# A change to a kernel

A Trainium2 kernel in raw Bass. Each change is traced through the code before it is run; then its result is given, and at the end why.

## The inputs

The reference program's inputs, by name, type and shape:

~~~text
x: float32 [32, 32, 512]
itok_B_0_15: int32 [32]
itok_B_8_3872: int32 [32]
L0_cond_weights: float32 [16, 32, 32]
L0_ffn_router_w: float32 [512, 16]
L0_ffn_router_b: float32 [16]
L0_ffn_router_bias: float32 [16]
L0_ffn_ew1: float32 [16, 512, 128]
L0_ffn_eb1: float32 [16, 128]
L0_ffn_ew2: float32 [16, 512, 128]
L0_ffn_eb2: float32 [16, 128]
L0_ffn_ew3: float32 [16, 128, 512]
L0_ffn_eb3: float32 [16, 512]
L0_ffn_sw1: float32 [512, 256]
L0_ffn_sb1: float32 [256]
L0_ffn_sw2: float32 [512, 256]
L0_ffn_sb2: float32 [256]
L0_ffn_sw3: float32 [256, 512]
L0_ffn_sb3: float32 [512]
L1_cond_log_dt: float32 [32]
L1_cond_C: float32 [32, 64, 2]
L1_cond_log_A_real: float32 [32, 64]
L1_cond_A_imag: float32 [32, 64]
L1_cond_D: float32 [32]
L1_ffn_gate_w: float32 [512, 8]
L1_ffn_up_w: float32 [512, 1024]
L1_ffn_down_w: float32 [1024, 512]
L1_ffn_fc1_w: float32 [512, 256]
L1_ffn_fc2_w: float32 [256, 512]
L1_ffn_expert_w: float32 [256, 256]
L1_ffn_ln_gamma: float32 [512]
L1_ffn_ln_beta: float32 [512]
~~~

## The kernel

This version passes the check below. Parts that the changes do not touch are left out, as marked.

~~~python
import math
from contextlib import ExitStack
import concourse.bass as bass
import numpy as np
from concourse import mybir
F32 = mybir.dt.float32
F32R = mybir.dt.float32r
I32 = mybir.dt.int32
U32 = mybir.dt.uint32
ALU = mybir.AluOpType
ACT = mybir.ActivationFunctionType
AX = mybir.AxisListType
P = 128
# ... lines 14 to 20 left out
def adaln_ffn_program(nc, x, cond, length, cond_w, router_w, router_b, router_bias, ew1, eb1, ew2, eb2, ew3, eb3,
                      sw1, sb1, sw2, sb2, sw3, sb3, log_dt, c_param, log_a_real, a_imag, d_param,
                      gate_w, up_w, down_w, fc1_w, fc2_w, expert_w, ln_gamma, ln_beta, out):
    B, C, T = x.shape
    N = B * C
    NT = N // P
    KC = T // P
    BT = P // C
    HALF = N // 2
    TH = NT // 2
    E, _, INTER = ew1.shape
    SH = sw1.shape[1] // INTER
    G = SH + E
    K = 2
    NB = (K * N - E) // P + E
    NSLOT = 32
    NG = 4
    INT1 = up_w.shape[1]
    JC = INT1 // P
    LAT = fc1_w.shape[1]
    LC = LAT // P
# ... lines 42 to 44 left out
    LJ = T // LI
    NL = 2 * LI + LJ + 2
# ... lines 47 to 52 stand in the diff
    bsplit = nc.dram_tensor("bsplit", [E, 2, 2 * P], F32R).ap()
    kpad = nc.dram_tensor("kpad", [C, PAD], F32).ap()
# ... lines 55 to 57 left out
        at = cursor[0]
        cursor[0] += size
        return [at]
    def at(reg, name, shape, dt=F32):
        width = int(np.prod(shape[1:])) * 4
        t = nc.alloc_sbuf_tensor_at(name, shape, dt, offset=reg[0])
        reg[0] += (width + 31) // 32 * 32
        return t
    main = region(3 * NT * T * 4)
    acc = at(main, "acc", [P, NT, T])
# ... lines 68 to 71 left out
    toep = at(toep_reg, "toep", [P, TS, T])
    exp_at = cursor[0]
    exp_reg = region((6 * WCOLS + 8 * HALF) * 4)
    wraw = at(exp_reg, "wraw", [P, 2, WCOLS])
    whi = at(exp_reg, "whi", [P, 2, WCOLS], F32R)
    wlo = at(exp_reg, "wlo", [P, 2, WCOLS], F32R)
    silu = at(exp_reg, "silu", [P, 2, HALF])
    hid = at(exp_reg, "hid", [P, 2, HALF])
    hidh = at(exp_reg, "hidh", [P, 2, HALF], F32R)
    hidl = at(exp_reg, "hidl", [P, 2, HALF], F32R)
    raw_at = cursor[0]
    raw_reg = region(2 * KC * INT1 * 4)
    upraw = at(raw_reg, "upraw", [P, KC, INT1])
    dnraw = at(raw_reg, "dnraw", [P, JC, T])
# ... lines 86 to 94 left out
    tri = at(r, "tri", [P, P])
    ones = at(r, "ones", [P, P])
# ... lines 97 to 107 left out
    uph = at(r, "uph", [P, KC, INT1], F32R)
    upl = at(r, "upl", [P, KC, INT1], F32R)
    u_t = at(r, "u_t", [P, C, KC, B])
# ... lines 111 to 123 stand in the diff
    r = [raw_at]
# ... lines 125 to 129 left out
    rank = at(r, "rank", [P, NT, E])
    tot = at(r, "tot", [P, NT, E])
    pre = at(r, "pre", [P, NT, E])
    assert r[0] <= raw_at + NT * P * 4
    r = [raw_at + KC * INT1 * 4]
    hotp = at(r, "hotp", [P, K * NT, P], F32R)
    hotb = at(r, "hotb", [P, K * NT, NSLOT], F32R)
# ... lines 137 to 142 stand in the diff
    bsil = at(r, "bsil", [P, 2, P])
# ... lines 144 to 149 left out
    yg = at(r, "yg", [P, 4, T])
# ... lines 151 to 163 left out
    r = [exp_at + 2 * KC * INT1 * 4 + N * KC * 4]
    sq = at(r, "sq", [P, 2, HALF])
    small = [cursor[0]]
# ... lines 167 to 174 stand in the diff
    bet = at(r, "bet", [P, T])
    b3m = at(small, "b3m", [G, T])
    fcraw = at(small, "fcraw", [P, KC, LAT])
    fc2raw = at(small, "fc2raw", [P, LC, T])
    ewt = at(small, "ewt", [P, LC, LAT])
# ... lines 180 to 186 left out
    b12 = at(small, "b12", [P, 2, G])
# ... lines 188 to 198 left out
    gk = at(small, "gk", [P, K, NT])
    sloti = at(small, "sloti", [P, K, NT], I32)
    tokx = at(small, "tokx", [P, NSLOT], I32)
# ... lines 202 to 210 left out
    spar = at(small, "spar", [P, 4, C])
    sdt = at(small, "sdt", [P, C])
    sw = at(small, "sw", [P, 14, C])
    dimh = at(small, "dimh", [P, C], F32R)
# ... lines 215 to 229 left out
    bank = [nc.alloc_psum_tensor(f"bank{i}", [P, 512], F32) for i in range(8)]
    ctx = ExitStack()
# ... lines 232 to 245 stand in the diff
    out_sem = sem("out_sem")
    IDENT, TRI, PLACES, ORDER = range(1, 5)
    const_ok = sem("const_ok")
    mixr_done, xst_ok, msk_ok, rank_done, rank_ok, hot_ok, tok_done, tok_ok, eji_ok, bex_ok = (
        sem(s) for s in ("mixr_done", "xst_ok", "msk_ok", "rank_done", "rank_ok", "hot_ok",
                         "tok_done", "tok_ok", "eji_ok", "bex_ok"))
    bexl_ok = sem("bexl_ok")
    bx_done, bxh_ok, bxl_ok, w12h_ok, w12l_ok, w3h_ok, w3l_ok, bh_done, bsil_ok, bhid_ok, bt_done, bhh_ok, bhl_ok = (
        sem(s) for s in ("bx_done", "bxh_ok", "bxl_ok", "w12h_ok", "w12l_ok", "w3h_ok", "w3l_ok", "bh_done",
                         "bsil_ok", "bhid_ok", "bt_done", "bhh_ok", "bhl_ok"))
    by_done, yout_ok, comb_ok = sem("by_done"), sem("yout_ok"), sem("comb_ok")
# ... lines 257 to 264 stand in the diff
        "soft_in", "soft_out", "gates_ok", "gt_done", "gt_ok", "b3_done", "b3_added"))
    exps_ok, angle_ok, trig_ok, lhs_ok, k_done, kout_ok, mask_ok = (sem(s) for s in (
        "exps_ok", "angle_ok", "trig_ok", "lhs_ok", "k_done", "kout_ok", "mask_ok"))
    cpart_ok, lenf_ok, stage_ok, b3z_ok = (sem(s) for s in (
        "cpart_ok", "lenf_ok", "stage_ok", "b3z_ok"))
    dimh_ok, rden_ok, dim_ok = (sem(s) for s in ("dimh_ok", "rden_ok", "dim_ok"))
    arev_ok, b12_ok, ewt_ok = sem("arev_ok"), sem("b12_ok"), sem("ewt_ok")
    xt_done, u_ok, conv_done, y_ok, yh_ok, yl_ok, uph_ok, upl_ok = (sem(s) for s in (
# ... lines 273 to 279 left out
    std_ok, nmr_ok, norm_ok, fin_ok = (sem(s) for s in ("std_ok", "nmr_ok", "norm_ok", "fin_ok"))
    def wait(eng, s, v):
        if isinstance(v, int) and v <= 0:
            return
        eng.wait_ge(s, v)
    def f(ap):
# ... lines 286 to 297 stand in the diff
            pe.matmul(dst, lh, rh, start=(k == 0), stop=False, **kw)
            pe.matmul(dst, lh, rl, start=False, stop=False, **kw)
            mm = pe.matmul(dst, ll, rh, start=False, stop=(k == n_k - 1), **kw)
        return mm
# ... lines 302 to 354 stand in the diff
        wait(sp, out_sem, 16 * NT)
    @block.gpsimd
    def _(pool):
        steps = [0]
        def link(ins):
            steps[0] += 1
            ins.then_inc(pool_step, 1)
            pool.wait_ge(pool_step, steps[0])
# ... lines 363 to 420 left out
        def angle_step(n):
            if n == 0:
                link(pool.tensor_tensor(decay[:, :, :], cols(w[DRE]), heads(lvals[:, :]), ALU.mult))
            elif n == 1:
                link(pool.tensor_tensor(turns[:, :, :], cols(w[DIM]), heads(lturn[:, :]), ALU.mult))
            elif n == 2:
                link(pool.tensor_tensor(turns[:, :, :], turns[:, :, :], heads(shq[:, :]), ALU.add))
            elif n == 3:
                link(pool.tensor_scalar(turns[:, :, :], turns[:, :, :], MAGIC, None, ALU.add))
            elif n == 4:
                link(pool.tensor_scalar(turns[:, :, :], turns[:, :, :], -MAGIC, None, ALU.add))
            elif n == 5:
                link(pool.tensor_tensor(angle[:, :, :], cols(f(dimh[:, :])), heads(lvals[:, :]), ALU.mult))
            elif n == 6:
                link(pool.tensor_scalar(term[:, :, :], turns[:, :, :], PI_1, None, ALU.mult))
            elif n == 7:
                link(pool.tensor_tensor(angle[:, :, :], angle[:, :, :], term[:, :, :], ALU.subtract))
            elif n == 8:
                link(pool.tensor_scalar(term[:, :, :], turns[:, :, :], PI_2, None, ALU.mult))
            elif n == 9:
                link(pool.tensor_tensor(angle[:, :, :], angle[:, :, :], term[:, :, :], ALU.subtract))
            elif n == 10:
                link(pool.tensor_tensor(term[:, :, :], cols(w[DLO]), heads(lvals[:, :]), ALU.mult))
            elif n == 11:
                link(pool.tensor_tensor(angle[:, :, :], angle[:, :, :], term[:, :, :], ALU.add))
            elif n == 12:
                link(pool.tensor_tensor(angle[:, :, :], angle[:, :, :], heads(shr[:, :]), ALU.add))
# ... lines 448 to 454 stand in the diff
            wait(pool, bx_done, j - 1)
            pool.indirect_dma_start(xg[:, j % 2, :], None, xrow,
                                    bass.IndirectOffsetOnAxis(ap=tokx[:, j:j + 1].bitcast(U32), axis=0))\
                .then_inc(xg_in[j % 2], 16)
# ... lines 459 to 473 stand in the diff
        link(pool.tensor_tensor(w[X1], ei, spar[:, 1, :], ALU.mult))
# ... lines 475 to 477 left out
        link(pool.tensor_tensor(w[X1], w[NR], spar[:, 1, :], ALU.mult))
        link(pool.tensor_tensor(w[X2], ei, w[EA], ALU.mult))
# ... lines 480 to 487 stand in the diff
            link(pool.tensor_tensor(w[X1], w[X1], w[X2], op))
# ... lines 489 to 506 stand in the diff
            i, k = n // K, n % K
            wait(pool, comb_ok, n - 3)
# ... lines 509 to 527 stand in the diff
            pool.tensor_tensor(acc[:, i, :], acc[:, i, :], bet[:, :], ALU.add).then_inc(resid_ok, 1)
        for j in range(JC):
            pool.wait_ge(dnh_ok, j + 1)
            pool.tensor_tensor(dnl[:, j, :], dnraw[:, j, :], f(dnh[:, j, :]), ALU.subtract).then_inc(dnl_ok, 1)
        pool.wait_ge(fch_ok, 1)
        pool.tensor_tensor(fcl[:, :, :], fcraw[:, :, :], f(fch[:, :, :]), ALU.subtract).then_inc(fcl_ok, 1)
    @block.scalar
    def _(act):
# ... lines 536 to 563 left out
        act.activation(sw[:, 1, :], sdt[:, :], ACT.Exp).then_inc(exps_ok, 1)
        for i in range(NT):
            wait(act, mixr_done, i + 1)
            wait(act, xrow_out[i % 2], 16 * (i // 2))
            act.activation(xstage[:, i % 2, :], bank[(2 * i + 1) % 8][:, :], ACT.Copy).then_inc(xst_ok, 1)
            wait(act, xst_ok, i + 1)
            act.dma_start(xrow[i * P:(i + 1) * P, :], xstage[:, i % 2, :]).then_inc(xrow_out[i % 2], 16)
# ... lines 571 to 610 stand in the diff
            act.activation(xth[:, par, :, :], bank[par][:, :].rearrange("p (k n) -> p k n", k=KC), ACT.Copy)\
                .then_inc(bxh_ok, 1)
        def y_out(n, par, m):
# ... lines 614 to 646 stand in the diff
                act.activation(decay[:, :, :], decay[:, :, :], ACT.Exp, scale=-1.0).then_inc(trig_ok, 1)
            if n == 1:
                for j in range(2):
                    wait(act, k_done, j + 1)
# ... lines 651 to 667 stand in the diff
            act.activation(arev[:, i % 2, :], acc[:, i, ::-1], ACT.Copy).then_inc(arev_ok, 1)
        wait(act, up_in, 16)
        for k in range(KC):
            act.activation(uph[:, k, :], upraw[:, k, :], ACT.Copy).then_inc(uph_ok, 1)
        for g in range(C // 4):
            wait(act, y_ok, g + 1)
            act.activation(ah[:, :, :].rearrange("p k (b h) -> p h k b", h=C)[:, 4 * g:4 * g + 4],
                           ycv[:, g % 2, :, :].rearrange("p h (k b) -> p h k b", k=KC), ACT.Copy).then_inc(yh_ok, 1)
        wait(act, conv_done, C)
# ... lines 677 to 713 left out
    def _(dve):
        steps = [0]
        def link(ins):
            steps[0] += 1
            ins.then_inc(vec_step, 1)
            dve.wait_ge(vec_step, steps[0])
        tt = dve.tensor_tensor
# ... lines 721 to 735 left out
        tt(rwl[:, :, :], rwraw[:, :, :], f(rwh[:, :, :]), ALU.subtract).then_inc(rw_ok, 1)
        for i in range(NT):
# ... lines 738 to 747 stand in the diff
            return ap.unsqueeze(1).broadcast_to([P, NT, n])
# ... lines 749 to 775 left out
# ... lines 776 to 783 stand in the diff
        dve.tensor_copy(b12[:, :, :], bank[1][:, 0:2 * G].rearrange("p (k g) -> p k g", k=2)).then_inc(b12_ok, 1)
        dve.wait_ge(b12_ok, 1)
        def add_y(uy, i):
            tile = uy % 2 * TH + i
# ... lines 788 to 814 stand in the diff
        for i in range(1, NT):
            link(tt(pre[:, i, :], pre[:, i - 1, :], tot[:, i - 1, :], ALU.add))
# ... lines 817 to 847 left out
        tt(hotp[:, :, :], pairs(srem[:, :, :], P), prow[:, :].unsqueeze(1).broadcast_to([P, K * NT, P]), ALU.is_equal)\
            .then_inc(hot_ok, 1)
        link(tt(hott[:, :, :], pairs(sblk[:, :, :], NSLOT),
                prow[:, 0:NSLOT].unsqueeze(1).broadcast_to([P, K * NT, NSLOT]), ALU.is_equal))
# ... lines 852 to 918 stand in the diff
# ... lines 919 to 983 left out
    def _(pe):
# ... lines 985 to 998 left out
        for i in range(NT):
# ... lines 1000 to 1002 left out
            mm = split3(pe, bank[0][:, i * E:(i + 1) * E], lambda k: (ah[:, k, s], al[:, k, s]),
                        lambda k: (rwh[:, k, :], rwl[:, k, :]), KC)
        mm.then_inc(lg_done, 1)
        wait(pe, bias_in, 64)
        wait(pe, xst_ok, TH + 1)
# ... lines 1008 to 1062 stand in the diff
            for k in range(KC):
                mm = pe.transpose(bank[par][:, k * P:(k + 1) * P], xg[:, par, k * P:(k + 1) * P], ident[:, :])
            mm.then_inc(bx_done, 1)
        def block_y(n, par):
            wait(pe, w3l_ok, n + 1)
            wait(pe, bhl_ok, n + 1)
# ... lines 1069 to 1082 stand in the diff
            for k in range(KC):
                pe.matmul(hv, xth[:, par, k, :], wh[:, k], start=False, stop=False)
# ... lines 1085 to 1108 stand in the diff
                    for h in range(16 * j, 16 * j + 16):
                        c = (h % 16) * LJ
# ... lines 1111 to 1118 stand in the diff
        for j in range(2):
            for i in range(TH):
                mm = pe.matmul(bank[4 + j][0:G, i * P:(i + 1) * P], gates[:, :, j * TH + i], ident[:, :],
                               start=True, stop=True)
            mm.then_inc(gt_done, 1)
        wait(pe, l1_in, 16 * 7)
# ... lines 1125 to 1145 stand in the diff
            for k in range(KC):
                mm = pe.transpose(bank[4 + i % 2][:, k * P:(k + 1) * P], arev[:, i % 2, (KC - 1 - k) * P:(KC - k) * P],
                                  ident[:, :])
            mm.then_inc(xt_done, 1)
# ... lines 1150 to 1234 left out
~~~

## The check

Each version is built for the chip and then run in the instruction-level simulator with its race detector on. The run must end, and the outputs must be finite and agree with the reference within bounds. A version can fail by a data race, a semaphore race, a deadlock, NaN or inf, wrong values, a read of memory that it has not written, or a refusal by the build. The simulator fills memory that was never written with NaN and refuses most reads of bytes that still belong to an earlier tile. The race detector takes semaphore waits and drains, with what follows from them, as order. Queue order serves between TensorE's matmuls and transposes, except in the row-tile case below; on another engine it does not order a compute instruction's write after an earlier compute instruction's read, whatever the distance. It also counts as data races, when nothing orders them, two engines on one PSUM bank and 32-partition quadrant, reads included; two matmuls from different row tiles of one tiling mode into one bank and quadrant; and two Pool instructions in which different Q7 cores both read or both write the same 16 partitions, the cores being counted from each operand's start partition. A wait on an engine's compute instruction covers its earlier compute instructions. Most reads of SBUF or PSUM bytes last written under another tensor's name are refused, padding included.

## Change 1, to the kernel above

~~~diff
--- before.py
+++ after.py
@@ -47,6 +47,8 @@
     PAD = P + T
     TS = 24
     WCOLS = 2 * KC * INTER + T
+    RAWS = 4
+    assert NB == 8 * RAWS - 1
     assert NB == NSLOT - 1 and INTER == P and SH == 2 and 2 * HN == P and G % 2 == 0
     xrow = nc.dram_tensor("xrow", [N, T], F32).ap()
     ysort = nc.dram_tensor("ysort", [NB * P, T], F32).ap()
@@ -111,13 +113,16 @@
     r = [raw_at]
     wbd = at(r, "wbd", [P, NT, P])
     wsel = at(r, "wsel", [P, NT, C])
-    ewraw = at(r, "ewraw", [P, LC, LAT])
     bstage = at(r, "bstage", [G, 2, P])
     sstage = at(r, "sstage", [C, 4, P])
     cstage = at(r, "cstage", [C, HN, 2])
     bexp = at(r, "bexp", [E, 2 * P])
     bexh = at(r, "bexh", [E, 2 * P], F32R)
     bexl = at(r, "bexl", [E, 2 * P], F32R)
+    assert r[0] <= raw_at + 2 * WCOLS * 4
+    r = [raw_at]
+    wrawx = at(r, "wrawx", [P, 2, WCOLS])
+    ewraw = at(r, "ewraw", [P, LC, LAT])
     blk = at(r, "blk", [P, 6, E])
     zrow = at(r, "zrow", [C, P])
     assert r[0] <= raw_at + KC * INT1 * 4
@@ -137,6 +142,8 @@
     hott = at(r, "hott", [P, K * NT, NSLOT])
     xg = at(r, "xg", [P, 2, T])
     assert r[0] <= raw_reg[0]
+    r = [raw_at + KC * INT1 * 4]
+    brow = at(r, "brow", [1, RAWS, 2, 2 * P], F32R)
     r = [exp_at + 6 * WCOLS * 4]
     xth = at(r, "xth", [P, 2, KC, P], F32R)
     xtl = at(r, "xtl", [P, 2, KC, P], F32R)
@@ -167,8 +174,6 @@
     ident = at(small, "ident", [P, P])
     onesr = at(small, "onesr", [1, P], F32R)
     prow = at(small, "prow", [P, P])
-    r = list(small)
-    brow = at(r, "brow", [1, 2, 2, 2 * P], F32R)
     r = list(small)
     gt = at(small, "gt", [G, N])
     gam = at(r, "gam", [P, T])
@@ -232,14 +237,14 @@
     def sem(name):
         return ctx.enter_context(nc.semaphore(name))
     xrow_out, bsplit_out = [sem("xrow_out0"), sem("xrow_out1")], sem("bsplit_out")
-    raw12_in, raw3_in, brow_in, xg_in, ys_out = ([sem(f"{n}{k}") for k in range(2)] for n in (
-        "raw12_in", "raw3_in", "brow_in", "xg_in", "ys_out"))
+    xg_in, ys_out = ([sem(f"{n}{k}") for k in range(2)] for n in ("xg_in", "ys_out"))
+    raw_in = [sem(f"raw_in{k}") for k in range(RAWS)]
+    sraw_in, swh_ok, swl_ok = sem("sraw_in"), sem("swh_ok"), sem("swl_ok")
     yg_in = [sem(f"yg_in{k}") for k in range(4)]
     bexp_in = sem("bexp_in")
     x_in = [sem(f"x_in{i}") for i in range(4)]
     cond_in, wsel_in, bias_in, router_in, s4_in, s4b_in, len_in = (sem(s) for s in (
         "cond_in", "wsel_in", "bias_in", "router_in", "s4_in", "s4b_in", "len_in"))
-    raw_in = [sem("raw_in0"), sem("raw_in1")]
     l1_in, ln_in, kz_in, kpad_in = (sem(s) for s in ("l1_in", "ln_in", "kz_in", "kpad_in"))
     toep_in = [sem(f"toep_in{g}") for g in range(4)]
     up_in, dn_in = sem("up_in"), sem("dn_in")
@@ -257,8 +262,6 @@
     pool_step, vec_step = sem("pool_step"), sem("vec_step")
     cidx_ok, wbd_ok, mix_done, ah_ok, al_ok = (sem(s) for s in ("cidx_ok", "wbd_ok", "mix_done", "ah_ok", "al_ok"))
     rw_ok, gw_ok, tr_done, spar_ok, lg_done = (sem(s) for s in ("rw_ok", "gw_ok", "tr_done", "spar_ok", "lg_done"))
-    whi_ok = [sem("whi_ok0"), sem("whi_ok1")]
-    wlo_ok = [sem("wlo_ok0"), sem("wlo_ok1")]
     a_done, c_done, y_done = sem("a_done"), sem("c_done"), sem("y_done")
     silu_ok, hid_ok, hidh_ok, hidl_ok, y_added = (sem(s) for s in ("silu_ok", "hid_ok", "hidh_ok", "hidl_ok", "y_added"))
     soft_in, soft_out, gates_ok, gt_done, gt_ok, b3_done, b3_added = (sem(s) for s in (
@@ -286,12 +289,16 @@
         return ap.bitcast(F32)
     xf = x.rearrange("b c t -> (b c) t")
     of = out.rearrange("b c t -> (b c) t")
-    LOOPS = ((2, 8), (8, 12), (12, NB // 2))
+    LOOPS = ((1, 3), (3, 5), (5, 7))
     W12 = slice(0, 2 * KC * P)
     W3 = slice(2 * KC * P, WCOLS)
-    def pair(i):
-        return ((i * 2 - 1, 1, i - 1), (i * 2, 0, i))
-    PEELED = ((NB - 2, (NB - 2) % 2, (NB - 2) // 2), (NB - 1, (NB - 1) % 2, (NB - 1) // 2))
+    def group(i):
+        return ((i * 4 - 1, 1, i * 2 - 1, 3, i - 1), (i * 4, 0, i * 2, 0, i), (i * 4 + 1, 1, i * 2, 1, i),
+                (i * 4 + 2, 0, i * 2 + 1, 2, i))
+    FIRST_BLOCKS = group(0)[1:]
+    LAST_BLOCKS = group(7)
+    def raw(s):
+        return wraw[:, s, :] if s < 2 else wrawx[:, s - 2, :]
     def split3(pe, dst, lhs, rhs, n_k, **kw):
         for k in range(n_k):
             (lh, ll), (rh, rl) = lhs(k), rhs(k)
@@ -302,53 +309,77 @@
     block = ctx.enter_context(nc.Block())
     @block.sync
     def _(sp):
-        def load_expert(par, w1, w2, w3):
-            sp.dma_start(wraw[:, par, 0:KC * P].rearrange("p (k m) -> p k m", k=KC), w1).then_inc(raw_in[par], 16)
-            sp.dma_start(wraw[:, par, KC * P:2 * KC * P].rearrange("p (k m) -> p k m", k=KC), w2)\
-                .then_inc(raw_in[par], 16)
-            sp.dma_start(wraw[:, par, 2 * KC * P:], w3).then_inc(raw_in[par], 16)
+        def load_shared(part, s):
+            cols = slice(part * P, (part + 1) * P)
+            sp.dma_start(raw(s)[:, 0:KC * P].rearrange("p (k m) -> p k m", k=KC),
+                         sw1[:, cols].rearrange("(k p) m -> p k m", p=P)).then_inc(sraw_in, 16)
+            sp.dma_start(raw(s)[:, KC * P:2 * KC * P].rearrange("p (k m) -> p k m", k=KC),
+                         sw2[:, cols].rearrange("(k p) m -> p k m", p=P)).then_inc(sraw_in, 16)
+            sp.dma_start(raw(s)[:, W3], sw3[cols, :]).then_inc(sraw_in, 16)
         sp.dma_start(condb[:, :], bass.AP(tensor=cond.tensor, offset=0, ap=[[0, P], [1, B]])).then_inc(cond_in, 16)
         for j in range(4):
             sp.dma_start(acc[:, 2 * j:2 * j + 2, :],
                          xf[2 * j * P:(2 * j + 2) * P, :].rearrange("(i p) t -> p i t", p=P)).then_inc(x_in[j], 16)
-        for par in range(2):
-            load_expert(par, sw1[:, par * P:(par + 1) * P].rearrange("(k p) m -> p k m", p=P),
-                        sw2[:, par * P:(par + 1) * P].rearrange("(k p) m -> p k m", p=P),
-                        sw3[par * P:(par + 1) * P, :])
-        def load_block(j, par, m):
+        load_shared(0, 1)
+        def load_block(j, s):
             e = sp.value_load(eji[0:1, bass.ds(j, 1)], min_val=0, max_val=E - 1)
-            for w, (src, dst) in enumerate(((ew1, 0), (ew2, KC * P))):
-                sp.dma_start(wraw[:, par, dst:dst + KC * P].rearrange("p (k m) -> p k m", k=KC),
-                             src[bass.ds(e, 1)].rearrange("o (k p) m -> p (o k) m", p=P)).then_inc(raw12_in[par], 16)
-            sp.dma_start(brow[:, par, :, :].bitcast(F32), bsplit[bass.ds(e, 1)].bitcast(F32)).then_inc(brow_in[par], 16)
-            sp.dma_start(wraw[:, par, W3], ew3[bass.ds(e, 1)].rearrange("o p n -> (o p) n")).then_inc(raw3_in[par], 16)
+            for src, dst in ((ew1, 0), (ew2, KC * P)):
+                sp.dma_start(raw(s)[:, dst:dst + KC * P].rearrange("p (k m) -> p k m", k=KC),
+                             src[bass.ds(e, 1)].rearrange("o (k p) m -> p (o k) m", p=P)).then_inc(raw_in[s], 16)
+            sp.dma_start(raw(s)[:, W3], ew3[bass.ds(e, 1)].rearrange("o p n -> (o p) n")).then_inc(raw_in[s], 16)
+            sp.dma_start(brow[:, s, :, :].bitcast(F32), bsplit[bass.ds(e, 1)].bitcast(F32)).then_inc(raw_in[s], 16)
         def y_to_dram(j, par):
             wait(sp, yout_ok, j + 1)
             sp.dma_start(ysort[bass.ds(j * P, P), :], yout[:, par, :]).then_inc(ys_out[par], 16)
         wait(sp, eji_ok, 1)
         wait(sp, bsplit_out, 32)
-        for par in range(2):
-            wait(sp, whi_ok[par], 1)
-            wait(sp, wlo_ok[par], 1)
-            load_block(par, par, 0)
-        def step(j, par, m, load=True, first=False):
+        wait(sp, tok_done, 1)
+        load_block(0, 0)
+        wait(sp, swl_ok, 1)
+        load_block(1, 1)
+        wait(sp, tr_done, 2)
+        wait(sp, hot_ok, 1 + K)
+        for s in range(2, RAWS):
+            load_block(s, s)
+        def step(j, par, s, load=True):
             if load:
                 wait(sp, w12l_ok, j + 1)
                 wait(sp, w3l_ok, j + 1)
                 wait(sp, bh_done, j + 1)
-                load_block(j + 2, par, m + 1)
-            if not first:
+                load_block(j + RAWS, s)
+            if not (isinstance(j, int) and j == 0):
                 y_to_dram(j - 1, 1 - par)
-        step(0, 0, 0, first=True)
-        for j, par, m in pair(1):
-            step(j, par, m)
+        for j, par, m, s, ms in FIRST_BLOCKS:
+            step(j, par, s)
         for lo, hi in LOOPS:
             with sp.Fori(lo, hi) as i:
-                for j, par, m in pair(i):
-                    step(j, par, m)
-        for j, par, m in PEELED:
-            step(j, par, m, load=False)
+                for j, par, m, s, ms in group(i):
+                    step(j, par, s)
+        for j, par, m, s, ms in LAST_BLOCKS:
+            if s == 3:
+                wait(sp, w12l_ok, j + 1)
+                wait(sp, w3l_ok, j + 1)
+                load_shared(1, s)
+            step(j, par, s, load=False)
         y_to_dram(NB - 1, (NB - 1) % 2)
+        def toeplitz(dst, h0, n, g):
+            sp.dma_start(toep[:, dst:dst + n, :],
+                         bass.AP(tensor=kpad.tensor, offset=h0 * PAD + 1, ap=[[1, P], [PAD, n], [1, T]]))\
+                .then_inc(toep_in[g], 16)
+        wait(sp, kz_in, 16)
+        wait(sp, kpad_in, 16)
+        for g in range(3):
+            toeplitz(g * TS // 3, g * TS // 3, TS // 3, g)
+        wait(sp, swl_ok, 2)
+        wait(sp, tr_done, 3)
+        sp.dma_start(upraw[:, :, :], up_w.rearrange("(k p) m -> p k m", p=P)).then_inc(up_in, 16)
+        wait(sp, b3_added, NT)
+        for dst, src in ((gam, ln_gamma), (bet, ln_beta)):
+            sp.dma_start(dst[:, :], bass.AP(tensor=src.tensor, offset=0, ap=[[0, P], [1, T]])).then_inc(ln_in, 16)
+        wait(sp, comb_ok, K * NT)
+        sp.dma_start(dnraw[:, :, :], down_w.rearrange("(j p) n -> p j n", p=P)).then_inc(dn_in, 16)
+        wait(sp, conv_done, C - TS)
+        toeplitz(0, TS, C - TS, 3)
         for i in range(NT):
             wait(sp, fin_ok, i + 1)
             sp.dma_start(of[i * P:(i + 1) * P, :], acc[:, i, :]).then_inc(out_sem, 16)
@@ -448,7 +479,7 @@
             elif n == 13:
                 pool.tensor_scalar(angle[:, :, :], angle[:, :, :], PI_SAFE, -PI_SAFE, ALU.min, ALU.max)\
                     .then_inc(angle_ok, 1)
-        EARLY = 4
+        EARLY = 8
         for n in range(EARLY):
             angle_step(n)
         def gather(j):
@@ -459,15 +490,14 @@
         wait(pool, tok_ok, 1)
         for par in range(2):
             wait(pool, xrow_out[par], 16 * NT // 2)
-        TRIG = 2 * (14 - EARLY)
-        for j in range(TRIG):
+        for j in range(14):
             gather(j)
-            if j % 2:
-                angle_step(EARLY + j // 2)
+            if j < 14 - EARLY:
+                angle_step(EARLY + j)
         pool.wait_ge(trig_ok, 2)
         link(pool.tensor_tensor(term[:, :, :], decay[:, :, :], angle[:, :, :], ALU.mult))
-        for j in range(TRIG, TRIG + 2):
-            gather(j)
+        gather(14)
+        gather(15)
         pool.wait_ge(rden_ok, 1)
         er, ei = term[:, :, NL - 1], term[:, :, NL - 2]
         link(pool.tensor_scalar(w[NR], er, -1.0, None, ALU.add))
@@ -480,8 +510,7 @@
         link(pool.tensor_tensor(w[X1], w[X1], w[X2], ALU.add))
         link(pool.tensor_tensor(w[X1], w[X1], w[RDEN], ALU.mult))
         link(pool.tensor_scalar(w[QI], w[X1], -1.0, None, ALU.mult))
-        for j in range(TRIG + 2, TRIG + 4):
-            gather(j)
+        gather(16)
         for dst, a, b, op in ((CR2, QR, QI, ALU.subtract), (CI2, QI, QR, ALU.add)):
             link(pool.tensor_tensor(w[X1], spar[:, 2, :], w[a], ALU.mult))
             link(pool.tensor_tensor(w[X2], spar[:, 3, :], w[b], ALU.mult))
@@ -489,18 +518,16 @@
             link(pool.tensor_scalar(w[dst], w[X1], 2.0, None, ALU.mult))
         def ncols(ap):
             return ap.unsqueeze(2).broadcast_to([P, C, LI])
+        gather(17)
         link(pool.tensor_tensor(lhs_k[:, :, :], term[:, :, LI:2 * LI], ncols(w[CR2]), ALU.mult))
         link(pool.tensor_tensor(tmp_k[:, :, :], term[:, :, 0:LI], ncols(w[CI2]), ALU.mult))
+        gather(18)
         pool.tensor_tensor(lhs_k[:, :, :], lhs_k[:, :, :], tmp_k[:, :, :], ALU.subtract).then_inc(lhs_ok, 1)
-        for j in range(TRIG + 4, NB):
+        for j in range(19, NB):
             gather(j)
         pool.wait_ge(kout_ok, 2)
         link(pool.tensor_tensor(kout[0:1, :, 0], kout[0:1, :, 0], drow[:, :], ALU.add))
         pool.dma_start(kpad[:, P:PAD].rearrange("h (i j) -> i h j", i=LI), kout[:, :, :]).then_inc(kpad_in, 16)
-        pool.wait_ge(kz_in, 16)
-        pool.wait_ge(kpad_in, 16)
-        def toeplitz(h0, n):
-            return bass.AP(tensor=kpad.tensor, offset=h0 * PAD + 1, ap=[[1, P], [PAD, n], [1, T]])
         wait(pool, ys_out[0], 16 * ((NB + 1) // 2))
         wait(pool, ys_out[1], 16 * (NB // 2))
         for n in range(K * NT):
@@ -509,19 +536,6 @@
             pool.indirect_dma_start(yg[:, n % 4, :], None, ysort,
                                     bass.IndirectOffsetOnAxis(ap=sloti[:, k, i:i + 1].bitcast(U32), axis=0))\
                 .then_inc(yg_in[n % 4], 16)
-            if n == 7:
-                pool.dma_start(toep[:, 0:TS // 3, :], toeplitz(0, TS // 3)).then_inc(toep_in[0], 16)
-        for g in range(1, 3):
-            pool.dma_start(toep[:, g * TS // 3:(g + 1) * TS // 3, :], toeplitz(g * TS // 3, TS // 3))\
-                .then_inc(toep_in[g], 16)
-        wait(pool, comb_ok, K * NT)
-        wait(pool, tr_done, 3)
-        for dst, src in ((gam, ln_gamma), (bet, ln_beta)):
-            pool.dma_start(dst[:, :], bass.AP(tensor=src.tensor, offset=0, ap=[[0, P], [1, T]])).then_inc(ln_in, 16)
-        pool.dma_start(upraw[:, :, :], up_w.rearrange("(k p) m -> p k m", p=P)).then_inc(up_in, 16)
-        pool.dma_start(dnraw[:, :, :], down_w.rearrange("(j p) n -> p j n", p=P)).then_inc(dn_in, 16)
-        pool.wait_ge(conv_done, C - TS)
-        pool.dma_start(toep[:, 0:C - TS, :], toeplitz(TS, C - TS)).then_inc(toep_in[3], 16)
         pool.wait_ge(ln_in, 32)
         for i in range(NT):
             pool.wait_ge(xt_done, i + 1)
@@ -571,40 +585,40 @@
             wait(act, mix_done, i + 1)
             act.activation(ah[:, :, i * P:(i + 1) * P], bank[2 * i % 8][:, :].rearrange("p (k n) -> p k n", k=KC), ACT.Copy)\
                 .then_inc(ah_ok, 1)
-        def split_hi(par, nth, y_needed):
-            wait(act, raw_in[par], 48 * nth if isinstance(nth, int) else nth * 48)
-            wait(act, y_done, y_needed)
-            act.activation(whi[:, par, :], wraw[:, par, :], ACT.Copy).then_inc(whi_ok[par], 1)
+        def split_hi(part, s):
+            wait(act, sraw_in, 48 * (part + 1))
+            act.activation(whi[:, 1, :], raw(s), ACT.Copy).then_inc(swh_ok, 1)
+        split_hi(0, 1)
+        wait(act, tr_done, 2)
+        act.activation(spar[:, :, :], bank[2][:, 0:4 * C].rearrange("p (k h) -> p k h", k=4), ACT.Copy)\
+            .then_inc(spar_ok, 1)
+        wait(act, spar_ok, 1)
+        act.activation(sw[:, 0, :], spar[:, 0, :], ACT.Exp).then_inc(exps_ok, 1)
         wait(act, soft_in, 1)
         act.activation(w1t[:, :, :], w1t[:, :, :], ACT.Exp).then_inc(soft_out, 1)
-        split_hi(0, 1, 0)
-        split_hi(1, 1, 0)
         wait(act, bexp_in, 32)
         act.activation(bexh[:, :], bexp[:, :], ACT.Copy).then_inc(bex_ok, 1)
         wait(act, bexl_ok, 1)
         act.dma_start(bsplit[:, 0, :].bitcast(F32), bexh[:, :].bitcast(F32)).then_inc(bsplit_out, 16)
         act.dma_start(bsplit[:, 1, :].bitcast(F32), bexl[:, :].bitcast(F32)).then_inc(bsplit_out, 16)
-        def unit(u):
-            par, q = u // 2, u % 2
+        def shared_silu(u):
             wait(act, a_done, u + 1)
             wait(act, hid_ok, u - 1)
-            act.activation(silu[:, q, :], bank[4 + q][:, :], ACT.Silu, bias=b12[:, 0, par:par + 1])\
+            act.activation(silu[:, u % 2, :], bank[4 + u % 2][:, :], ACT.Silu, bias=b12[:, 0, u // 2:u // 2 + 1])\
                 .then_inc(silu_ok, 1)
+        def shared_hi(u):
             wait(act, hid_ok, u + 1)
             wait(act, y_done, (u - 1) * 4)
-            act.activation(hidh[:, q, :], hid[:, q, :], ACT.Copy).then_inc(hidh_ok, 1)
+            act.activation(hidh[:, u % 2, :], hid[:, u % 2, :], ACT.Copy).then_inc(hidh_ok, 1)
         wait(act, b12_ok, 1)
-        for u in range(4):
-            unit(u)
-        wait(act, tr_done, 2)
-        act.activation(spar[:, :, :], bank[4][:, 0:4 * C].rearrange("p (k h) -> p k h", k=4), ACT.Copy)\
-            .then_inc(spar_ok, 1)
-        wait(act, spar_ok, 1)
-        act.activation(sw[:, 0, :], spar[:, 0, :], ACT.Exp).then_inc(exps_ok, 1)
-        def w12_hi(n, par, m, free):
-            wait(act, raw12_in[par], m * 32 + 32)
-            wait(act, bh_done, free)
-            act.activation(whi[:, par, W12], wraw[:, par, W12], ACT.Copy).then_inc(w12h_ok, 1)
+        for u in range(2):
+            shared_silu(u)
+        for u in range(2):
+            shared_hi(u)
+        def w12_hi(n, par, s, ms):
+            wait(act, raw_in[s], ms * 64 + 64)
+            wait(act, bh_done, n - 1)
+            act.activation(whi[:, par, W12], raw(s)[:, W12], ACT.Copy).then_inc(w12h_ok, 1)
         def x_hi(n, par):
             wait(act, bx_done, n + 1)
             wait(act, bh_done, n - 1)
@@ -614,33 +628,32 @@
             wait(act, by_done, n + 1)
             wait(act, ys_out[par], m * 16)
             act.activation(yout[:, par, :], bank[6 + par][:, :], ACT.Copy).then_inc(yout_ok, 1)
-        def step(j, par, m, load=True, ahead=True, first=False):
-            if load:
-                w12_hi(j + 1, 1 - par, m + par, j)
+        def step(j, par, m, s, ms, load=True, ahead=True):
             wait(act, bh_done, j + 1)
             wait(act, bhid_ok, j - 1)
             act.activation(bsil[:, par, :], bank[2 + par][:, 0:P], ACT.Silu).then_inc(bsil_ok, 1)
-            wait(act, raw3_in[par], m * 16 + 16)
             wait(act, by_done, j - 1)
-            act.activation(whi[:, par, W3], wraw[:, par, W3], ACT.Copy).then_inc(w3h_ok, 1)
-            if not first:
+            act.activation(whi[:, par, W3], raw(s)[:, W3], ACT.Copy).then_inc(w3h_ok, 1)
+            if not (isinstance(j, int) and j == 0):
                 y_out(j - 1, 1 - par, m + par - 1)
             if ahead:
                 x_hi(j + 2, par)
             wait(act, bt_done, j + 1)
             wait(act, by_done, j - 1)
             act.activation(bhh[:, par, :], bank[2 + par][:, 2 * P:3 * P], ACT.Copy).then_inc(bhh_ok, 1)
-        wait(act, y_done, 16)
+            if load:
+                w12_hi(j + 2, par, (s + 2) % RAWS, ms + (s + 2) // RAWS)
         w12_hi(0, 0, 0, 0)
-        for n in range(2):
-            x_hi(n, n)
-        step(0, 0, 0, first=True)
-        for j, par, m in pair(1):
-            step(j, par, m)
+        x_hi(0, 0)
+        wait(act, y_done, 8)
+        w12_hi(1, 1, 1, 0)
+        x_hi(1, 1)
+        for blk_ in FIRST_BLOCKS:
+            step(*blk_)
         for n, (lo, hi) in enumerate(LOOPS):
             with act.Fori(lo, hi) as i:
-                for j, par, m in pair(i):
-                    step(j, par, m)
+                for blk_ in group(i):
+                    step(*blk_)
             if n == 0:
                 wait(act, angle_ok, 1)
                 act.activation(angle[:, :, :], angle[:, :, :], ACT.Sin).then_inc(trig_ok, 1)
@@ -651,17 +664,21 @@
                     act.activation(kout[:, j * 16:(j + 1) * 16, :],
                                    bank[4 + j][0:LI, :].rearrange("p (h j) -> p h j", j=LJ), ACT.Copy)\
                         .then_inc(kout_ok, 1)
-        for j, par, m in PEELED:
-            step(j, par, m, load=(j < NB - 1), ahead=False)
+        for blk_ in LAST_BLOCKS:
+            step(*blk_, load=(blk_[0] + 2 < NB), ahead=(blk_[0] + 2 < NB))
         y_out(NB - 1, (NB - 1) % 2, (NB - 1) // 2)
+        split_hi(1, 3)
         for j in range(2):
             wait(act, gt_done, j + 1)
             act.activation(gt[:, j * HALF:(j + 1) * HALF], bank[4 + j][0:G, :], ACT.Copy).then_inc(gt_ok, 1)
         wait(act, tr_done, 3)
-        act.activation(ewt[:, :, :], bank[2][:, 0:LC * LAT].rearrange("p (a l) -> p a l", a=LC), ACT.Copy)\
+        act.activation(ewt[:, :, :], bank[3][:, 0:LC * LAT].rearrange("p (a l) -> p a l", a=LC), ACT.Copy)\
             .then_inc(ewt_ok, 1)
         wait(act, l1_in, 16 * 7)
         act.activation(gwh[:, :, :], gwraw[:, :, :], ACT.Copy).then_inc(gw_ok, 1)
+        for u in range(2, 4):
+            shared_silu(u)
+            shared_hi(u)
         for i in range(NT):
             wait(act, comb_ok, K * (i + 1))
             wait(act, xt_done, i - 1)
@@ -738,10 +755,10 @@
             dve.wait_ge(ah_ok, i + 1)
             tt(al[:, :, i * P:(i + 1) * P], bank[2 * i % 8][:, :].rearrange("p (k n) -> p k n", k=KC),
                f(ah[:, :, i * P:(i + 1) * P]), ALU.subtract).then_inc(al_ok, 1)
-        def split_lo(par, nth, y_needed):
-            wait(dve, whi_ok[par], nth)
-            wait(dve, y_done, y_needed)
-            tt(wlo[:, par, :], wraw[:, par, :], f(whi[:, par, :]), ALU.subtract).then_inc(wlo_ok[par], 1)
+        def split_lo(part, s):
+            wait(dve, swh_ok, part + 1)
+            tt(wlo[:, 1, :], raw(s), f(whi[:, 1, :]), ALU.subtract).then_inc(swl_ok, 1)
+        split_lo(0, 1)
         def tiles(ap, n):
             return ap.unsqueeze(2).broadcast_to([P, NT, n])
         def rows(ap, n):
@@ -776,8 +793,9 @@
         tt(w2t[:, :, :], oh1[:, :, :], oh2[:, :, :], ALU.add).then_inc(msk_ok, 1)
         dve.wait_ge(msk_ok, 1)
         tt(gates[:, SH:G, :].rearrange("p e i -> p i e"), w2t[:, :, :], sc[:, :, :], ALU.mult).then_inc(gates_ok, 1)
-        split_lo(0, 1, 0)
-        split_lo(1, 1, 0)
+        dve.wait_ge(dim_ok, 1)
+        dve.tensor_copy(dimh[:, :], sw[:, 3, :]).then_inc(dimh_ok, 1)
+        dve.reciprocal(sw[:, 6, :], sw[:, 5, :]).then_inc(rden_ok, 1)
         wait(dve, bex_ok, 1)
         tt(bexl[:, :], bexp[:, :], f(bexh[:, :]), ALU.subtract).then_inc(bexl_ok, 1)
         dve.wait_ge(tr_done, 1)
@@ -788,27 +806,21 @@
             wait(dve, y_done, uy * 4 + i + 1)
             wait(dve, y_added, uy * 4 + i - 7)
             tt(acc[:, tile, :], bank[i][:, :], acc[:, tile, :], ALU.add).then_inc(y_added, 1)
-        def unit(u):
-            par, q = u // 2, u % 2
+        def shared_hid(u):
+            q, part = u % 2, u // 2
             wait(dve, c_done, u + 1)
             wait(dve, silu_ok, u + 1)
             wait(dve, hidh_ok, u - 1)
             wait(dve, hidl_ok, u - 1)
-            dve.scalar_tensor_tensor(hid[:, q, :], bank[6 + q][:, :], b12[:, 1, par:par + 1],
+            dve.scalar_tensor_tensor(hid[:, q, :], bank[6 + q][:, :], b12[:, 1, part:part + 1],
                                      silu[:, q, :], ALU.add, ALU.mult).then_inc(hid_ok, 1)
-            if u:
-                add_y(u - 1, 0)
+        def shared_lo(u):
             wait(dve, hidh_ok, u + 1)
             wait(dve, y_done, (u - 1) * 4)
-            tt(hidl[:, q, :], hid[:, q, :], f(hidh[:, q, :]), ALU.subtract).then_inc(hidl_ok, 1)
-            if u:
-                for i in range(1, TH):
-                    add_y(u - 1, i)
-        unit(0)
-        unit(1)
+            tt(hidl[:, u % 2, :], hid[:, u % 2, :], f(hidh[:, u % 2, :]), ALU.subtract).then_inc(hidl_ok, 1)
         dve.wait_ge(rank_done, 1)
-        link(dve.tensor_copy(rank[:, :, :], bank[4][:, 0:NT * E].rearrange("p (i e) -> p i e", e=E)))
-        dve.tensor_copy(tot[:, :, :], bank[4][:, NT * E:2 * NT * E].rearrange("p (i e) -> p i e", e=E))\
+        link(dve.tensor_copy(rank[:, :, :], bank[2][:, 0:NT * E].rearrange("p (i e) -> p i e", e=E)))
+        dve.tensor_copy(tot[:, :, :], bank[2][:, NT * E:2 * NT * E].rearrange("p (i e) -> p i e", e=E))\
             .then_inc(rank_ok, 1)
         dve.wait_ge(rank_ok, 1)
         link(dve.memset(pre[:, 0, :], 0.0))
@@ -852,67 +864,86 @@
         for k in range(K):
             tt(hotb[:, k * NT:(k + 1) * NT, :], hott[:, k * NT:(k + 1) * NT, :],
                tokf[:, :].unsqueeze(2).broadcast_to([P, NT, NSLOT]), ALU.mult).then_inc(hot_ok, 1)
-        unit(2)
+        shared_hid(0)
+        shared_lo(0)
         dve.wait_ge(tok_done, 1)
-        dve.tensor_copy(tokx[:, :], bank[5][:, 0:NSLOT]).then_inc(tok_ok, 1)
-        unit(3)
-        for i in range(TH):
-            add_y(3, i)
-        dve.wait_ge(dim_ok, 1)
-        dve.tensor_copy(dimh[:, :], sw[:, 3, :]).then_inc(dimh_ok, 1)
-        dve.reciprocal(sw[:, 6, :], sw[:, 5, :]).then_inc(rden_ok, 1)
+        dve.tensor_copy(tokx[:, :], bank[3][:, 0:NSLOT]).then_inc(tok_ok, 1)
+        shared_hid(1)
+        shared_lo(1)
+        for u in range(2):
+            for i in range(TH):
+                add_y(u, i)
         dve.wait_ge(lenf_ok, 1)
         tt(mask[:, :, :, :].rearrange("p r k b -> p (r k) b"), lenf[:, :].unsqueeze(1).broadcast_to([P, 2 * KC, B]),
            tpos[:, :, :].rearrange("p r k -> p (r k)").unsqueeze(2).broadcast_to([P, 2 * KC, B]), ALU.is_gt)\
             .then_inc(mask_ok, 1)
-        def w12_lo(n, par, free):
+        def w12_lo(n, par, s):
             wait(dve, w12h_ok, n + 1)
-            wait(dve, bh_done, free)
-            tt(wlo[:, par, W12], wraw[:, par, W12], f(whi[:, par, W12]), ALU.subtract).then_inc(w12l_ok, 1)
+            wait(dve, bh_done, n - 1)
+            tt(wlo[:, par, W12], raw(s)[:, W12], f(whi[:, par, W12]), ALU.subtract).then_inc(w12l_ok, 1)
         def x_lo(n, par):
             wait(dve, bxh_ok, n + 1)
             wait(dve, bh_done, n - 1)
             tt(xtl[:, par, :, :], bank[par][:, :].rearrange("p (k n) -> p k n", k=KC), f(xth[:, par, :, :]),
                ALU.subtract).then_inc(bxl_ok, 1)
-        def step(j, par, m, load=True, ahead=True):
-            if load:
-                w12_lo(j + 1, 1 - par, j)
+        def step(j, par, m, s, ms, ahead=True):
             wait(dve, bsil_ok, j + 1)
             wait(dve, bt_done, j - 1)
             tt(bhid[:, par, :], bank[2 + par][:, P:2 * P], bsil[:, par, :], ALU.mult).then_inc(bhid_ok, 1)
             wait(dve, w3h_ok, j + 1)
             wait(dve, by_done, j - 1)
-            tt(wlo[:, par, W3], wraw[:, par, W3], f(whi[:, par, W3]), ALU.subtract).then_inc(w3l_ok, 1)
+            tt(wlo[:, par, W3], raw(s)[:, W3], f(whi[:, par, W3]), ALU.subtract).then_inc(w3l_ok, 1)
             if ahead:
                 x_lo(j + 2, par)
             wait(dve, bhh_ok, j + 1)
             wait(dve, by_done, j - 1)
             tt(bhl[:, par, :], bank[2 + par][:, 2 * P:3 * P], f(bhh[:, par, :]), ALU.subtract).then_inc(bhl_ok, 1)
-        w12_lo(0, 0, 0)
+            if ahead:
+                w12_lo(j + 2, par, (s + 2) % RAWS)
         for n in range(2):
+            w12_lo(n, n, n)
             x_lo(n, n)
-        step(0, 0, 0)
-        for j, par, m in pair(1):
-            step(j, par, m)
+        for blk_ in FIRST_BLOCKS:
+            step(*blk_)
         for lo, hi in LOOPS:
             with dve.Fori(lo, hi) as i:
-                for j, par, m in pair(i):
-                    step(j, par, m)
-        for j, par, m in PEELED:
-            step(j, par, m, load=(j < NB - 1), ahead=False)
+                for blk_ in group(i):
+                    step(*blk_)
+        for blk_ in LAST_BLOCKS:
+            step(*blk_, ahead=(blk_[0] + 2 < NB))
+        split_lo(1, 3)
         dve.wait_ge(gw_ok, 1)
         tt(gwl[:, :, :], gwraw[:, :, :], f(gwh[:, :, :]), ALU.subtract).then_inc(gw_ok, 1)
         for i in range(NT):
             wait(dve, b3_done, i + 1)
             tt(acc[:, i, :], bank[i % 2][:, :], acc[:, i, :], ALU.add).then_inc(b3_added, 1)
+        def combine(n0, n1):
+            for n in range(n0, n1):
+                i, k = n // K, n % K
+                wait(dve, yg_in[n % 4], 16 * (n // 4 + 1))
+                if k:
+                    wait(dve, comb_ok, n)
+                dve.scalar_tensor_tensor(acc[:, i, :], yg[:, n % 4, :], gk[:, k, i:i + 1], acc[:, i, :], ALU.mult,
+                                         ALU.add).then_inc(comb_ok, 1)
         wait(dve, b3_added, NT)
-        for n in range(K * NT):
-            i, k = n // K, n % K
-            wait(dve, yg_in[n % 4], 16 * (n // 4 + 1))
-            if k:
-                wait(dve, comb_ok, n)
-            dve.scalar_tensor_tensor(acc[:, i, :], yg[:, n % 4, :], gk[:, k, i:i + 1], acc[:, i, :], ALU.mult, ALU.add)\
-                .then_inc(comb_ok, 1)
+        combine(0, 2)
+        shared_hid(2)
+        for par in range(2):
+            wait(dve, ys_out[par], 16 * ((NB + 1 - par) // 2))
+        shared_lo(2)
+        combine(2, 6)
+        shared_hid(3)
+        wait(dve, comb_ok, 6)
+        for i in range(3):
+            add_y(2, i)
+        shared_lo(3)
+        combine(6, 8)
+        wait(dve, comb_ok, 8)
+        add_y(2, 3)
+        for i in range(TH):
+            add_y(3, i)
+            wait(dve, y_added, 12 + i + 1)
+            combine(8 + 2 * i, 10 + 2 * i)
         dve.wait_ge(mask_ok, 1)
         for i in range(NT):
             wait(dve, xt_done, i + 1)
@@ -1008,55 +1039,50 @@
         for k in range(2):
             mm = pe.matmul(bank[1][:, k * G:(k + 1) * G], bstage[:, k, :], ident[0:G, 0:G], start=True, stop=True)
         mm.then_inc(tr_done, 1)
+        wait(pe, s4b_in, 32)
+        wait(pe, s4_in, 64)
+        wait(pe, stage_ok, 1)
+        for k in range(4):
+            mm = pe.matmul(bank[2][:, k * C:(k + 1) * C], sstage[:, k, :], ident[0:C, 0:C], start=True, stop=True)
+        mm.then_inc(tr_done, 1)
         def y_products(u):
-            par, q = u // 2, u % 2
+            q = u % 2
             wait(pe, hidh_ok, u + 1)
             wait(pe, hidl_ok, u + 1)
             for i in range(TH):
                 s = slice(i * P, (i + 1) * P)
                 wait(pe, y_added, u * 4 + i - 3)
                 split3(pe, bank[i][:, :], lambda k: (hidh[:, q, s], hidl[:, q, s]),
-                       lambda k: (whi[:, par, W3], wlo[:, par, W3]), 1).then_inc(y_done, 1)
-        def unit(u):
-            par, q = u // 2, u % 2
-            wait(pe, whi_ok[par], 1)
-            wait(pe, wlo_ok[par], 1)
+                       lambda k: (whi[:, 1, W3], wlo[:, 1, W3]), 1).then_inc(y_done, 1)
+        def shared_products(u):
+            q = u % 2
+            wait(pe, swh_ok, u // 2 + 1)
+            wait(pe, swl_ok, u // 2 + 1)
             tok = slice(q * HALF, (q + 1) * HALF)
             for off, ready, sem_done, dst in ((0, silu_ok, a_done, 4), (KC, hid_ok, c_done, 6)):
                 wait(pe, ready, u - 1)
                 split3(pe, bank[dst + q][:, :],
-                       lambda k: (whi[:, par, (off + k) * P:(off + k + 1) * P],
-                                  wlo[:, par, (off + k) * P:(off + k + 1) * P]),
+                       lambda k: (whi[:, 1, (off + k) * P:(off + k + 1) * P],
+                                  wlo[:, 1, (off + k) * P:(off + k + 1) * P]),
                        lambda k: (ah[:, k, tok], al[:, k, tok]), KC).then_inc(sem_done, 1)
-            if u:
-                y_products(u - 1)
         wait(pe, xst_ok, NT)
-        unit(0)
-        wait(pe, b12_ok, 1)
-        unit(1)
+        shared_products(0)
         wait(pe, const_ok, TRI)
         wait(pe, msk_ok, 1)
-        wait(pe, silu_ok, 1)
+        wait(pe, spar_ok, 1)
         wm = w2t[:, :, :].rearrange("p i e -> p (i e)")
-        pe.matmul(bank[4][:, 0:NT * E], tri[:, :], wm, start=True, stop=True)
-        pe.matmul(bank[4][:, NT * E:2 * NT * E], ones[:, :], wm, start=True, stop=True).then_inc(rank_done, 1)
+        pe.matmul(bank[2][:, 0:NT * E], tri[:, :], wm, start=True, stop=True)
+        pe.matmul(bank[2][:, NT * E:2 * NT * E], ones[:, :], wm, start=True, stop=True).then_inc(rank_done, 1)
+        shared_products(1)
+        wait(pe, hot_ok, 1 + K)
+        for n in range(K * NT):
+            mm = pe.matmul(bank[3][:, 0:NSLOT], hotp[:, n, :], hotb[:, n, :], start=(n == 0), stop=(n == K * NT - 1))
+        mm.then_inc(tok_done, 1)
         wait(pe, rank_ok, 1)
-        unit(2)
-        wait(pe, hot_ok, 1 + K)
-        wait(pe, silu_ok, 2)
-        for n in range(K * NT):
-            mm = pe.matmul(bank[5][:, 0:NSLOT], hotp[:, n, :], hotb[:, n, :], start=(n == 0), stop=(n == K * NT - 1))
-        mm.then_inc(tok_done, 1)
+        wait(pe, b12_ok, 1)
         wait(pe, tok_ok, 1)
-        unit(3)
-        y_products(3)
-        wait(pe, s4b_in, 32)
-        wait(pe, s4_in, 64)
-        wait(pe, stage_ok, 1)
-        wait(pe, silu_ok, 4)
-        for k in range(4):
-            mm = pe.matmul(bank[4][:, k * C:(k + 1) * C], sstage[:, k, :], ident[0:C, 0:C], start=True, stop=True)
-        mm.then_inc(tr_done, 1)
+        for u in range(2):
+            y_products(u)
         def transpose_x(n, par, m):
             wait(pe, xg_in[par], m * 16 + 16)
             wait(pe, bxl_ok, n - 1)
@@ -1069,14 +1095,13 @@
             wait(pe, yout_ok, n - 1)
             split3(pe, bank[6 + par][:, :], lambda k: (bhh[:, par, :], bhl[:, par, :]),
                    lambda k: (whi[:, par, W3], wlo[:, par, W3]), 1).then_inc(by_done, 1)
-        def step(j, par, m, ahead=True, first=False):
+        def step(j, par, m, s, ms, ahead=True):
             wait(pe, bxl_ok, j + 1)
             wait(pe, w12l_ok, j + 1)
-            wait(pe, brow_in[par], m * 16 + 16)
             wait(pe, bhl_ok, j - 1)
             h = bank[2 + par][:, 0:2 * P]
             for part in range(2):
-                pe.matmul(h, onesr[:, :], brow[:, par, part, :], start=(part == 0), stop=False)
+                pe.matmul(h, onesr[:, :], brow[:, s, part, :], start=(part == 0), stop=False)
             wh = whi[:, par, W12].rearrange("p (w k m) -> p k w m", w=2, k=KC)
             wl = wlo[:, par, W12].rearrange("p (w k m) -> p k w m", w=2, k=KC)
             hv = h.rearrange("p (w m) -> p w m", w=2)
@@ -1085,24 +1110,22 @@
                 pe.matmul(hv, xth[:, par, k, :], wl[:, k], start=False, stop=False)
                 mm = pe.matmul(hv, xtl[:, par, k, :], wh[:, k], start=False, stop=(k == KC - 1))
             mm.then_inc(bh_done, 1)
-            if not first:
+            if not (isinstance(j, int) and j == 0):
                 block_y(j - 1, 1 - par)
             if ahead:
                 transpose_x(j + 2, par, m + 1)
             wait(pe, bhid_ok, j + 1)
             pe.transpose(bank[2 + par][:, 2 * P:3 * P], bhid[:, par, :], ident[:, :]).then_inc(bt_done, 1)
-        wait(pe, y_added, 16)
         for n in range(2):
+            wait(pe, y_added, 4 + n + 1)
             transpose_x(n, n, 0)
-        wait(pe, hid_ok, 4)
-        wait(pe, spar_ok, 1)
-        step(0, 0, 0, first=True)
-        for j, par, m in pair(1):
-            step(j, par, m)
+        wait(pe, y_added, 8)
+        for blk_ in FIRST_BLOCKS:
+            step(*blk_)
         for n, (lo, hi) in enumerate(LOOPS):
             with pe.Fori(lo, hi) as i:
-                for j, par, m in pair(i):
-                    step(j, par, m)
+                for blk_ in group(i):
+                    step(*blk_)
             if n == 1:
                 wait(pe, lhs_ok, 1)
                 for j in range(2):
@@ -1111,8 +1134,8 @@
                         mm = pe.matmul(bank[4 + j][0:LI, c:c + LJ], lhs_k[:, h, :], term[:, h, 2 * LI:2 * LI + LJ],
                                        start=True, stop=True)
                     mm.then_inc(k_done, 1)
-        for j, par, m in PEELED:
-            step(j, par, m, ahead=False)
+        for blk_ in LAST_BLOCKS:
+            step(*blk_, ahead=(blk_[0] + 2 < NB))
         block_y(NB - 1, (NB - 1) % 2)
         wait(pe, gates_ok, 2)
         wait(pe, kout_ok, 2)
@@ -1125,21 +1148,28 @@
         wait(pe, bhl_ok, NB)
         for m in range(LC):
             for l in range(LC):
-                mm = pe.matmul(bank[2][:, m * LAT + l * P:m * LAT + (l + 1) * P], ewraw[:, l, m * P:(m + 1) * P],
+                mm = pe.matmul(bank[3][:, m * LAT + l * P:m * LAT + (l + 1) * P], ewraw[:, l, m * P:(m + 1) * P],
                                ident[:, :], start=True, stop=True)
         mm.then_inc(tr_done, 1)
-        wait(pe, gt_ok, 2)
-        for i in range(NT):
+        for i in range(NT):
+            wait(pe, gt_ok, i // TH + 1)
             wait(pe, b3_added, i - 1)
             pe.matmul(bank[i % 2][:, :], gt[:, i * P:(i + 1) * P], b3m[:, :], start=True, stop=True).then_inc(b3_done, 1)
+        wait(pe, gt_ok, 2)
+        wait(pe, yout_ok, NB)
+        shared_products(2)
+        shared_products(3)
+        wait(pe, b3_added, NT)
         wait(pe, ewt_ok, 1)
-        wait(pe, yout_ok, NB)
+        y_products(2)
+        y_products(3)
+        wait(pe, hid_ok, 4)
         for a in range(LC):
             for m in range(LC):
                 mm = pe.matmul(bank[6 + a][:, :], ewt[:, m, a * P:(a + 1) * P], fc2raw[:, m, :],
                                start=(m == 0), stop=(m == LC - 1))
             mm.then_inc(m2_done, 1)
-        wait(pe, gt_ok, 2)
+        wait(pe, silu_ok, 4)
         for i in range(NT):
             wait(pe, arev_ok, i + 1)
             wait(pe, u_ok, i - 1)
~~~

### Trace

1. Hunks in order.
- Constants: `RAWS = 4`, `assert NB == 8 * RAWS - 1`.
- SBUF: `wrawx` [P,2,WCOLS] over the front of the raw region, `ewraw`/`blk`/`zrow` behind it, `brow` with four slots over `hotp`.
- Semaphores: `raw_in[0..3]`, `sraw_in`, `swh_ok`, `swl_ok` replace the old sets.
- `group(i)`, FIRST_BLOCKS, LAST_BLOCKS, LOOPS.
- SP: four-slot loads, late `load_shared(1, 3)`, plus the toep, upraw, gam/bet and dnraw loads.
- Pool: EARLY 8, gathers respaced, those DMAs removed.
- ACT: spar copy early, shared part 0 before the blocks, part 1 after them, `w12_hi(j + 2)`.
- DVE: the same split, with `combine` interleaved with `add_y(2..3)`.
- PE: sstage and rank in bank 2, tokens in bank 3, `ewt` in bank 3, shared part 1 after b3.

2. Sizes. T=512, KC=4, N=1024, NT=8, TH=4; E=16 gives NB = 2032//128 + 16 = 31 = 8*4-1. WCOLS=1536. In the first raw area wbd 4096, wsel 1024, bstage 1024, sstage 2048, cstage 512 (HN=64) and the three bexp tensors 3072 make 11776 <= 12288, so the new assert holds. Then wrawx 12288, and ewraw 2048 if LAT=256, blk 384, zrow 512: 15232. The old total was 14720 and passed an assert against KC*INT1*4 with INT1 a multiple of 128; INT1=1024 gives 16384, and even 960 rounded to tiles means 1024. It fits. brow is 4*2*256*4 = 8192 bytes, exactly hotp's 16*128*4, short of hotb and xg.

3. Does brow or wrawx land on live data? `load_block(0, 0)` waits `tok_done`, after the last PE read of hotp. Slots 2 and 3 wait `tr_done` 2 (bstage, sstage), `hot_ok` 1+K (DVE's rank, tot, pre uses) and `bsplit_out` 32 (bexh, bexl). Slot 1 waits `swl_ok` 1, and DVE had itself waited `swh_ok`, so both readers are covered. The names in left-out lines 125 to 129 cannot be checked further.

4. Slot arithmetic. group(0)[1:] is blocks 0, 1, 2 in slots 0, 1, 2. group(1) is 3, 4, 5, 6 with slots 3, 0, 1, 2 and ms 0, 1, 1, 1. group(7) is 27 to 30. Loads of j+4 run for j=0..26, hence 4..30. `w12_hi(j + 2, par, (s + 2) % RAWS, ms + (s + 2) // RAWS)`: j=3 gives block 5, slot 1, ms 1, wait 128, right; j=27 gives block 29, slot 1, ms 7, wait 512 = 8 loads of 64, right. Each wait demands the full total, and the next load into a slot waits `w12l_ok`, `w3l_ok` and `bh_done` at j+1. No partial count of a later load can satisfy an earlier wait. PE's brow read lost `brow_in`, but `w12l_ok` j+1 follows `w12h_ok`, which follows `raw_in[s]` at 64 per block.

5. PSUM in phase one. sstage writes bank 2 after the logits; rank waits `spar_ok`; `y_products` waits `rank_ok`, `tok_ok` and `b12_ok` before banks 0 to 3. `transpose_x(0)` waits `y_added` 5, the second read of bank 0; n=1 waits 6; step 0 waits 8. Banks are guarded, as the Trainium skill's PSUM page asks for any two engines.

6. Can phase one stall? ACT reaches `split_hi(0, 1)`, then needs `tr_done` 2, which PE issues before any shared work. DVE's `dim_ok` wait moved ahead of rank; its producer is in left-out lines, and the visible input `exps_ok` now comes earlier. Nothing printed closes a cycle. Pool issues gathers 0..13, then waits `trig_ok` 2; ACT reaches it after block 10, which needs only x up to 12. PE's `lhs_ok` wait follows block 18 and x(20); Pool increments `lhs_ok` without waiting for PE after gather 18, then gathers on. It moves.

7. Phase-two weights. `load_shared(1, 3)` at j=27 waits `w12l_ok` and `w3l_ok` 28. `split_hi(1, 3)` follows `y_out(30)`, hence `by_done` 31, so PE is finished with whi and wlo slot 1. PE enters `shared_products(2)` after `gt_ok` 2 (banks 4, 5) and `yout_ok` 31 (banks 6, 7). DVE waits both `ys_out` before writing hidl, the place of yout by the sizes. y_products(2) follows `b3_added` NT and `ewt_ok`, freeing banks 0, 1 and 3.

8. Is acc complete when it is consumed? DVE's order is `combine(0, 2)` (`comb_ok` reaches 2), `shared_hid(2)`, `shared_lo(2)`, `combine(2, 6)` (`comb_ok` 6), `shared_hid(3)` (`hid_ok` 4), and only then `for i in range(3): add_y(2, i)`. add_y(2, 0) has uy=2, tile 0: it reads and writes `acc[:, 0, :]`. Tile 1 follows, then tile 2; `add_y(2, 3)` comes after `comb_ok` 8.

9. The consumer on ACT is `wait(act, comb_ok, K * (i + 1))`, `wait(act, xt_done, i - 1)`, then `act.activation(arev[:, i % 2, :], acc[:, i, ::-1], ACT.Copy)`. For i=0 the waits are `comb_ok` 2 and none. Before this loop ACT ran `shared_silu(3)` and `shared_hi(3)`, whose waits are `a_done` 4, `hid_ok` 4 and `y_done` 8. Does any imply add_y(2, 0)? `hid_ok` 4 is incremented just before it on DVE; `y_done` 8 dates from phase one. The answer is no: ACT's read of tile 0 and DVE's write of tile 0 are unordered. Previously every addition preceded the combine, so `comb_ok` was enough.

10. How far does it reach? For i=1 the waits are `comb_ok` 4 and `xt_done` 0, so tile 1 is exposed too. For i=2, `xt_done` 1 requires PE past y_products(3), whose last product waits `y_added` 12; that covers tiles 2 and 3. For tiles 4 to 7 DVE waits `y_added` 12+i+1 before the combine, so `comb_ok` covers them. The hole is tiles 0 and 1, and an early read would also lack the second shared half.

11. Remaining places. gam and bet overwrite gt after `b3_added` NT, closed. upraw waits `swl_ok` 2 and `tr_done` 3, closed for slot 3 and ewraw. dnraw waits `comb_ok` 16. The toep loads now start on `kpad_in` instead of deep in the yg gathers; which tensors share that region is left out. DVE's later u_t writes follow `y_done` 16.

12. Weighing. Loop indices, slots and banks hold together, and no cycle shows. The unordered pair on `acc[:, 0, :]` (ACT's arev copy against DVE's `add_y(2, 0)`) exists on every schedule, since no semaphore joins them. Wrong values would be only a consequence in timing. The forecast is a data race report.

Verdict before the run: it fails with a data race (chance of passing: 5 in 100).

### Result

The version failed with a data race.

~~~text
RaceCondition: Single-core race (core 0)
READ(acc_49) without proper synchronization with prior op WRITE(acc_49) which is DVE instruction #297, but this READ is only synchronized with DVE instructions through #296.
Prior Instruction I-2766 : DVE TensorTensor wait:S[y_added]>=1 out=[dt.float32@acc_49_set:[[4096, 128], [1, 512]]] in=[dt.float32@bank0_set:[[512, 128], [1, 512]], dt.float32@acc_49_set:[[4096, 128], [1, 512]]] op=AluOpType.add  update:S[y_added]++1
Current Instruction I-1900 : ACT Activation wait:S[comb_ok]>=2 out=[dt.float32@arev_123_set:[[1024, 128], [1, 512]]] in=[dt.float32@acc_49_set+511:[[4096, 128], [-1, 512]], 0, 1, 0] func=ActivationFunctionType.Copy  update:S[arev_ok]++1
~~~

## Why change 1 failed

Another version passed the same check. Against the failing version:

~~~diff
--- before.py
+++ after.py
@@ -679,8 +679,10 @@
         for u in range(2, 4):
             shared_silu(u)
             shared_hi(u)
+        wait(act, y_done, 16)
         for i in range(NT):
             wait(act, comb_ok, K * (i + 1))
+            wait(act, y_added, 2 * TH + i + 1)
             wait(act, xt_done, i - 1)
             act.activation(arev[:, i % 2, :], acc[:, i, ::-1], ACT.Copy).then_inc(arev_ok, 1)
         wait(act, up_in, 16)
~~~

The rule comes from the message and from the skill's architecture page: engines run in parallel, and only semaphores order them.

The blamed write waits `S[y_added]>=1` and reads `bank0`. In `wait(dve, y_added, uy * 4 + i - 7)` that is 8 + 0 - 7 = 1, so DVE #297 is `add_y(2, 0)`, which updates `acc[:, 0, :]`.

The reader is the first `arev` copy, waiting `comb_ok` 2. DVE already reached 2 in `combine(0, 2)`. ACT's latest knowledge of DVE is `hid_ok` 4 from `shared_hid(3)`, the compute instruction just before `add_y(2, 0)`. That matches "only synchronized with DVE instructions through #296". In the passing kernel every `add_y` preceded every combine, so `comb_ok` also covered the additions.

`wait(act, y_added, 2 * TH + i + 1)` cures this: 9 for tile 0, which `add_y(2, 0)` raises, and 10 for tile 1. `wait(act, y_done, 16)` orders ACT behind PE's last product, which itself waits `y_added` 12, so by the code it too covers `add_y(2, 0)` to `add_y(2, 3)`. It may also protect bytes that `arev` shares with operands of those products, but the placement of `arev` is left out.

A chip could be harmed too: ACT may copy tile 0 without the second shared half, giving wrong values (not run).

The trace in hindsight. The forecast was right. Step 9 decided it: `hid_ok` 4 comes just before `add_y(2, 0)`, and `comb_ok` 2 much earlier, exactly the message's #296 and #297. Step 10's limit also recounts: the last product of `y_products(3)` waits 12 + 3 - 3 = 12, so from i=2 on `xt_done` or `comb_ok` covers the additions. The message names only tile 0; tile 1 is the same gap by the code, and the passing version closes both. Step 7's placement of yout on hidl, step 6's `dim_ok` producer and step 11's toep region rested on left-out lines. The trace did not ask what `arev` overlays; the added `y_done` 16 may guard that too, but the printed code does not decide it. The pass closes the checker's side of the doubts about stalls and slots.

To carry over. When accumulations into one buffer are interleaved so that another engine's semaphore no longer counts the last write of each tile, list every writer per tile and check that the consumer's wait value is reached only after the last one.
